# A change to a kernel

A Trainium2 kernel in raw Bass. Each change is traced through the code before it is run; then its result is given, and at the end why.

## The inputs

From the reference program:

~~~python
kernel_name = 'mk_adaln_d1_jaxref_r4_bde05e'
_drawn_inputs = setup_inputs
def setup_inputs(seed: int=0):
    np.random.seed(seed)
    _w = jnp.asarray
    def _L0_attn_setup():
        import jax, jax.numpy as jnp
        import numpy as np
        ROPE_THETA = 10000.0
        def _apply_rope(x, theta=ROPE_THETA):
            L, d_k = (x.shape[-2], x.shape[-1])
            inv_freq = 1.0 / theta ** (jnp.arange(0, d_k, 2, dtype=jnp.float32) / d_k)
            ang = jnp.arange(L, dtype=jnp.float32)[:, None] * inv_freq[None, :]
            ang = jnp.repeat(ang, 2, axis=-1)
            xr = x.reshape(x.shape[:-1] + (d_k // 2, 2))
            rot = jnp.stack((-xr[..., 1], xr[..., 0]), axis=-1).reshape(x.shape)
            return x * jnp.cos(ang) + rot * jnp.sin(ang)
        key = jax.random.key(seed)
        k1, k2, k3 = jax.random.split(key, 3)
        B, L, D = (2, 512, 512)
        std_qkv = np.sqrt(2.0 / (D + 3 * D)).astype(np.float32)
        std_o = np.sqrt(2.0 / (D + D)).astype(np.float32)
        return {'x': jax.random.normal(k1, (B, L, D), dtype=jnp.float32), 'W_qkv': jax.random.normal(k2, (3 * D, D), dtype=jnp.float32) * std_qkv, 'W_o': jax.random.normal(k3, (D, D), dtype=jnp.float32) * std_o}
    _L0_attn_in = _L0_attn_setup()
    def _L0_ffn_setup():
        import jax, jax.numpy as jnp
        import numpy as np
        TOP_K = 2
        key = jax.random.key(seed)
        k0, k1, k2, k3 = jax.random.split(key, 4)
        B, S, D, E, H = (4, 256, 512, 16, 256)
        x = jax.random.normal(k0, (B, S, D), jnp.float32) * 0.02
        Wg = jax.random.normal(k1, (E, D), jnp.float32) * 0.02
        balance_bias = jnp.zeros((E,), jnp.float32)
        W1 = jax.random.normal(k2, (E, D, H), jnp.float32) * 0.02
        W2 = jax.random.normal(k3, (E, H, D), jnp.float32) * 0.02
        return {'x': x, 'Wg': Wg, 'balance_bias': balance_bias, 'W1': W1, 'W2': W2}
    _L0_ffn_in = _L0_ffn_setup()
    _L0_c = _w((lambda *s: np.random.randn(*s).astype(np.float32) * 0.05)(4, 512))
    _L0_wmod = _w((lambda *s: np.random.randn(*s).astype(np.float32) * 0.05)(512, 6 * 512) * 512 ** (-0.5))
    _d = {'L0_attn_x': _L0_attn_in['x'], 'L0_attn_W_qkv': _L0_attn_in['W_qkv'], 'L0_attn_W_o': _L0_attn_in['W_o'], 'L0_ffn_Wg': _L0_ffn_in['Wg'], 'L0_ffn_balance_bias': _L0_ffn_in['balance_bias'], 'L0_ffn_W1': _L0_ffn_in['W1'], 'L0_ffn_W2': _L0_ffn_in['W2'], 'L0_c': _L0_c, 'L0_wmod': _L0_wmod}
    _x0 = _d['L0_attn_x']
    _d['L0_attn_x'] = jax.random.normal(jax.random.fold_in(jax.random.key(seed), 1), (4, 1024, 512), dtype=_x0.dtype)
    del _x0
    return _d
def setup_inputs(seed=0):
    import zlib
    import numpy as np
    out = dict(_drawn_inputs(seed))
    spreads = {'L0_ffn_balance_bias': (0.0, 0.8)}
    factors = {'L0_attn_W_qkv': 3.076,
     'L0_attn_W_o': 2.773,
     'L0_ffn_Wg': 4.448,
     'L0_ffn_W1': 4.239,
     'L0_ffn_W2': 4.152}
    for name, (base, spread) in spreads.items():
        noise = np.random.default_rng([zlib.crc32(name.encode()), seed]).standard_normal(out[name].shape)
        drawn = base * np.exp(spread * noise) if base else spread * noise
        out[name] = jnp.asarray(drawn.astype(out[name].dtype))
    for name, factor in factors.items():
        out[name] = (out[name] * factor).astype(out[name].dtype)
    return out
~~~

## The kernel

This version passes the check below. Parts that the changes do not touch are left out, as marked.

~~~python
import concourse.bass as bass
from concourse import mybir
from contextlib import ExitStack
B, L, D, H = 4, 1024, 512, 16
DH = D // H
E, F = 16, 256
P = 128
NT = L // P
TT = B * NT
C = D // P
HG = 4
G = H // HG
QC = 512
NQC = L // QC
EPS = 1e-5
SCALE = 1.0 / float(DH) ** 0.5
MROW = 3 * DH
STEPS = 24
GROUPS = B * G
BANKS = 7
PROBS = 4
PRIMED = 1
def project_step(i, t):
    return STEPS * (i - 1) + 3 * t - 13
def norm_step(b, t):
    return project_step(G * b, t) - 4
# ... lines 27 to 35 left out
PROJECT = {project_step(i, t): (i, t) for i in range(GROUPS) for t in range(NT)}
TURN = {step + 2: it for step, it in PROJECT.items()}
NORM_A = {norm_step(b, t): (b, t) for b in range(B) for t in range(NT)}
# ... lines 39 to 46 left out
SECOND = {second_step(b, t): (b, t) for b in range(B) for t in range(NT)}
SECOND_STAT = {step + 1: bt for step, bt in SECOND.items()}
SECOND_H = {step + 2: bt for step, bt in SECOND.items()}
SECOND_T = {step + 3: bt for step, bt in SECOND.items()}
SECOND_L = {step + 4: bt for step, bt in SECOND.items()}
# ... lines 52 to 63 stand in the diff
    i, n = divmod(step, STEPS)
    return sum(SUMS[n % 2::2]) * i + sum(SUMS[n % 2:n + 1:2])
# ... lines 66 to 69 left out
    if step in SCORE:
# ... lines 71 to 73 left out
        if step in table:
            major, minor = table[step]
            uses.append((kind, (2 if kind in ("max_turn", "den") else NT) * major + minor))
    if step in SCORE:
        uses.append(("max", NM * SCORE[step][0] + SCORE[step][1] + 1))
    if step in PROJECT:
# ... lines 80 to 83 left out
    handed, bank, before = [-1] * BANKS, {}, {}
    for k, use in enumerate(RING):
# ... lines 86 to 91 left out
        before[use] = handed[bank[use]]
        handed[bank[use]] = k
    return bank, before
BANK, BEFORE = place_uses()
SLOTS = -(-(2 * B * L + E * (P - 1)) // P)
assert SLOTS % 4 == 0
SA, CA, GA, SB, CB, GB = range(6)
MB_S, MB_C = 0, 1
def adaln_block(nc, x, w_qkv_t, w_o_t, wg_t, bal, w1, w2, c_t, w_mod, ident, masks, rope, k_ones,
                counts, tok_ids, earlier_t, out):
    f32, f32r, bf16 = mybir.dt.float32, mybir.dt.float32r, mybir.dt.bfloat16
    i32, u32 = mybir.dt.int32, mybir.dt.uint32
    ALU, ACT, AX = mybir.AluOpType, mybir.ActivationFunctionType, mybir.AxisListType
    ds = bass.ds
    mod_dram = nc.dram_tensor("mod_dram", [6, B, D], f32, kind="Internal").ap()
    w_dram = nc.dram_tensor("w_dram", [2, G, P, C, 384], f32, kind="Internal").ap()
# ... lines 108 to 111 left out
    with ctx:
        def sem(name):
            return ctx.enter_context(nc.semaphore(name))
# ... lines 115 to 120 left out
        ident_f = keep("ident_f", [P, P])
        logits = keep("logits", [P, TT, E])
        with ExitStack() as part:
            def sb(name, shape, dt=f32):
                return part.enter_context(nc.sbuf_tensor(name, shape, dt))
            w_parts = sb("w_parts", [P, 2, 2, C, 384], f32r)
            h_hi = sb("h_hi", [P, C, L], f32r)
            h_lo = sb("h_lo", [P, C, L], f32r)
            stack_t = sb("stack_t", [P, 2, 2, HG, L], f32r)
            parts = sb("parts", [P, 4, 2 * P], f32r)
            v_tok = sb("v_tok", [P, 2, NT, HG, DH])
            probs = sb("probs", [P, PROBS, 2, QC])
            prob_sum = sb("prob_sum", [P, 2, 2, QC])
            ones = sb("ones", [P, DH])
            y_t = sb("y_t", [P, G, L])
            w_out = sb("w_out", [P, G, D])
            w_gate = sb("w_gate", [P, C, E])
            trig = sb("trig", [P, 2, 2, NT, DH])
            masks_b = sb("masks_b", [P, 2, P], bf16)
            ident_b = sb("ident_b", [P, P], bf16)
# ... lines 141 to 147 stand in the diff
            h2 = sb("h2", [P, D])
            h2_t = sb("h2_t", [P, C, P])
            rope_a = sb("rope_a", [P, 2, 2 * P])
# ... lines 151 to 159 left out
            max_tok = sb("max_tok", [P, NT // 2, MROW + 2 * HG])
            c_sb = sb("c_sb", [P, C, B])
            c_exp = sb("c_exp", [P, C, B])
# ... lines 163 to 282 stand in the diff
                sem("stat_step"), sem("rstd_step"), sem("rstd_pow"), sem("rstd_ready"))
            stat_ready, x_hat_ready, h_scaled = sem("stat_ready"), sem("x_hat_ready"), sem("h_scaled")
            ht_ps, ht_hi, ht_lo = sem("ht_ps"), sem("ht_hi"), sem("ht_lo")
            qkv_ps, rope_terms, v_ready, roped = sem("qkv_ps"), sem("rope_terms"), sem("v_ready"), sem("roped")
# ... lines 287 to 301 left out
            x1_out, h2_out = sem("x1_out"), sem("h2_out")
            PIECES = 6
            stack_dram = nc.dram_tensor("stack_dram", [GROUPS * G, P, 4, 2 * P], f32, kind="Internal").ap()
            with nc.Block() as block:
# ... lines 306 to 316 stand in the diff
                    def load_x(b, t):
                        u = b * NT + t
# ... lines 319 to 337 stand in the diff
                                .then_inc(mod2_in, 16)
# ... lines 339 to 346 left out
                    def parts_to_dram(i, j):
                        sp.wait_ge(parts_lo, NT * i + 2 * j + 2)
                        sp.dma_start(stack_dram[G * i + j, :, :, :], parts[:, :, :].bitcast(f32)).then_inc(stack_out, 16)
                    def stack_parts(i, j):
# ... lines 351 to 356 stand in the diff
                        for k, pieces in enumerate(((0, 2), (1, 2), (0, 3))):
                            for s, piece in enumerate(pieces):
# ... lines 359 to 367 stand in the diff
                            load_x(*LOAD_X[step])
                        if step in LOAD_W:
                            load_w(LOAD_W[step])
# ... lines 371 to 387 left out
                def _(pe):
# ... lines 389 to 413 left out
                    def first_norm(b, t):
# ... lines 415 to 417 left out
                        for c in range(C):
                            mm = nc.tensor.transpose(ring[:, BANK[use], c * P:c * P + P],
                                                     x_hat[:, c * P:c * P + P], ident_f[:, :])
                        mm.then_inc(ht_ps, 1)
                    def project(i, t):
# ... lines 423 to 435 stand in the diff
                        mm.then_inc(qkv_ps, 1)
# ... lines 437 to 444 left out
                    def score_rows(i, m):
# ... lines 446 to 448 left out
                        diagonal = kc == qt // 4
# ... lines 450 to 455 stand in the diff
                                              stack_t[0:MROW, i % 2, 1, h, kc * 512:kc * 512 + width],
# ... lines 457 to 488 left out
                    def values(step):
# ... lines 490 to 494 left out
                            pe.wait_ge(v_ready, NT * (i + 1))
# ... lines 496 to 501 stand in the diff
                                                  start=first, stop=last)
                        mm.then_inc(pv_done, 1)
# ... lines 504 to 531 left out
                    def gate_logits(b, t):
# ... lines 533 to 535 left out
                        for c in range(C):
# ... lines 537 to 543 stand in the diff
                            score_rows(SCORE[step][0], SCORE[step][1])
# ... lines 545 to 565 left out
                def _(act):
                    def exponentials(step):
# ... lines 568 to 573 stand in the diff
                        bank = BANK["columns", 2 * step]
                        nc.scalar.activation(probs[:, step % PROBS, :, q0:QC], ring[:, bank:bank + 2, q0:QC], ACT.Exp)\
                            .then_inc(exp_ready, 1)
                    def normalise(b, t):
# ... lines 578 to 580 left out
                        act.wait_ge(rstd_ready, u + 1)
                        nc.scalar.activation(x_hat[:, :], x_in[:, u % 2, :], ACT.Identity, bias=rstd[:, u % 2, 2:3],
                                             scale=rstd[:, u % 2, 1:2]).then_inc(x_hat_ready, 1)
# ... lines 584 to 595 stand in the diff
                        act.wait_ge(h_scaled, C * (u + 1))
                        nc.scalar.copy(h_hi[:, :, t * P:t * P + P], turned).then_inc(ht_hi, 1)
# ... lines 598 to 604 left out
                    def high_parts(i, t):
# ... lines 606 to 611 left out
                        nc.scalar.copy(parts[:, 0:4:2, cols],
                                       ring[:, BANK[use], 0:2 * P].rearrange("p (s n) -> p s n", s=2)).then_inc(parts_hi, 1)
# ... lines 614 to 619 stand in the diff
                        nc.scalar.copy(stack_t[MROW:MROW + 2 * HG, i % 2, 0, :, half * QC:half * QC + QC],
                                       row.unsqueeze(1).to_broadcast([2 * HG, HG, QC])).then_inc(max_in, 1)
                    def take_output(i, qc):
# ... lines 623 to 628 stand in the diff
                        act.wait_ge(den_ps, 2 * i + qc + 1)
                        den = ring[:, BANK[use], :]
                        nc.scalar.activation(den, den, ACT.Ln).then_inc(den_log, 1)
                    def reciprocal(i, qc):
                        use = ("den", 2 * i + qc)
                        act.wait_ge(den_log, 2 * i + qc + 1)
                        den = ring[:, BANK[use], :]
                        nc.scalar.activation(den, den, ACT.Exp, scale=-1.0).then_inc(den_exp, 1)
# ... lines 637 to 643 left out
                    def take_logits(b, t):
# ... lines 645 to 656 stand in the diff
                            high_parts(*TURN[step])
# ... lines 658 to 671 left out
                def _(dve):
# ... lines 673 to 783 left out
                    def second_normalise(b, t):
# ... lines 785 to 791 left out
                        nc.vector.scalar_tensor_tensor(out=h2[:, :], in0=x1[:, u % 2, :],
                                                       scalar=mean_var2[:, u % 2, 0:1], in1=mod_b[:, MB_C, :],
                                                       op0=ALU.subtract, op1=ALU.mult).then_inc(x_hat2, 1)
                        dve.wait_ge(rstd2_ready, u + 1)
                        dve.wait_ge(x_hat2, u + 1)
# ... lines 797 to 803 stand in the diff
                            maximum(SCORE[step][0], SCORE[step][1])
# ... lines 805 to 825 left out
                def _(pool):
# ... lines 827 to 847 left out
                    def sum_probs(step):
# ... lines 849 to 863 left out
                        nc.gpsimd.tensor_tensor(total[:, :, q0:QC], then[:, :, q0:QC], now[:, :, q0:QC], ALU.add)\
                            .then_inc(summed[0], 1)
# ... lines 866 to 873 stand in the diff
                    def rope_sum(i, t):
                        u = NT * i + t
# ... lines 876 to 884 stand in the diff
                            gate_out_weights(*GATE_OUT[step])
                        if 0 <= step < STEPS * GROUPS and SUMS[step % STEPS] and step % 2 == 0:
# ... lines 887 to 890 left out
        with ExitStack() as part:
            def sb(name, shape, dt=f32):
                return part.enter_context(nc.sbuf_tensor(name, shape, dt))
# ... lines 894 to 907 left out
            with ExitStack() as inner:
# ... lines 909 to 943 left out
                tok_ps = inner.enter_context(nc.psum_tensor("tok_ps", [P, SLOTS], f32))
                with nc.Block() as block:
                    @block.sync
                    def _(sp):
                        sp.dma_start(bal_b[:, :], bal.to_broadcast([P, E])).then_inc(tab_in, 16)
                        sp.dma_start(count[:, :], counts).then_inc(tab_in, 16)
                        sp.dma_start(ids[:, :], tok_ids).then_inc(tab_in, 16)
                        sp.dma_start(earlier[:, :], earlier_t).then_inc(tab_in, 16)
                        for b in range(B):
                            sp.dma_start(gb_b[:, b, :], mod_dram[GB, b:b + 1, :].to_broadcast([P, D]))\
                                .then_inc(gb_in, 16)
                        sp.wait_ge(gb_in, 16 * B)
                    @block.scalar
                    def _(act):
                        act.wait_ge(tab_in, 64)
                        act.dma_start(w1_sb[:, :, :, :], w1).then_inc(w_in[0], 16)
                        act.dma_start(w2_sb[:, :, :, :], w2).then_inc(w_in[1], 16)
                        act.wait_ge(r_dve, 1)
                        nc.scalar.activation(score[:, :, :], z[:, :, :], ACT.Exp, scale=-1.0).then_inc(r_act, 1)
# ... lines 963 to 979 left out
                    def _(pool):
                        nc.gpsimd.memset(all_ones[:, :], 1.0).then_inc(filled, 1)
                        nc.gpsimd.memset(restart[:, :, :], 1.0).then_inc(filled, 1)
                        pool.wait_ge(pos_ready, 1)
                        pool.wait_ge(tab_in, 64)
                        for t in range(TT):
                            if t >= 4:
                                pool.wait_ge(ids_ps, t - 3)
                            nc.gpsimd.tensor_scalar(sel_row[:, t % 4, 1, :], count[:, :], row_f[:, t, 1:2], None,
                                                    ALU.is_equal)\
                                .then_inc(row_selected, 1)
# ... lines 991 to 1215 left out
                    def _(sp):
                        for t in range(EARLY):
                            if t % 2 == 0:
                                sp.wait_ge(y_read, PRIMED + 4 * (t // 2 + 1))
                            sp.dma_start(x_early[:, t, :], x1_dram[t, :, :]).then_inc(early_in, 16)
                        sp.wait_ge(early_in, 16 * EARLY)
# ... lines 1222 to 1231 left out
                def _(sp):
                    for t in range(TT):
                        k = t % DEPTH
                        if t >= DEPTH:
                            sp.wait_ge(out_s[k], 16 * (t // DEPTH))
                        sp.dma_start(y_pair[:, k, :, :],
                                     y_dram[2 * P * t:2 * P * t + 2 * P, :].rearrange("(p n) d -> p n d", n=2)).then_inc(y_in[k], 16)
                        if t >= EARLY:
                            sp.dma_start(x_late[:, t - EARLY, :], x1_dram[t, :, :]).then_inc(late_in[k], 16)
                @block.scalar
                def _(act):
                    for t in range(TT + 2):
                        if t < TT:
                            k = t % DEPTH
                            act.wait_ge(y_in[k], 16 * (t // DEPTH + 1))
                            nc.scalar.activation(y_pair[:, k, 1, :], y_pair[:, k, 1, :], ACT.Copy, scale=weight[:, t, 1:2])\
                                .then_inc(m_b, 1)
                        if t >= 2:
                            u = t - 2
                            act.wait_ge(m_x, u + 1)
                            act.dma_start(out_tiles[u, :, :], y_pair[:, u % DEPTH, 0, :]).then_inc(out_s[u % DEPTH], 16)
                    for k in range(DEPTH):
                        act.wait_ge(out_s[k], 16 * (TT // DEPTH))
                @block.vector
                def _(dve):
                    for t in range(TT):
                        k = t % DEPTH
                        y = y_pair[:, k, 0, :]
                        dve.wait_ge(m_b, t + 1)
                        nc.vector.scalar_tensor_tensor(out=y, in0=y, scalar=weight[:, t, 0:1], in1=y_pair[:, k, 1, :],
                                                       op0=ALU.mult, op1=ALU.add).then_inc(m_w, 1)
                        dve.wait_ge(m_w, t + 1)
                        nc.vector.tensor_tensor(y, y, gb_b[:, t // NT, :], ALU.mult).then_inc(m_g, 1)
                        dve.wait_ge(m_g, t + 1)
                        if t >= EARLY:
                            dve.wait_ge(late_in[k], 16 * ((t - EARLY) // DEPTH + 1))
                        x_at = x_early[:, t, :] if t < EARLY else x_late[:, t - EARLY, :]
                        nc.vector.tensor_tensor(y, y, x_at, ALU.add).then_inc(m_x, 1)
def _constants(np):
    ident = np.eye(P, dtype=np.float32)
    later = np.triu(np.ones((P, P), np.float32), 1) * np.float32(-1e30)
    masks = np.ascontiguousarray(np.stack([later, later.T], 1))
# ... lines 1274 to 1276 left out
    rope = np.stack([np.concatenate([cos, cos], 1), np.concatenate([-sin, sin], 1)])
    rope = rope.astype(np.float32).reshape(2, 1, NT, P, DH) * np.array([SCALE, 1.0], np.float32).reshape(1, 2, 1, 1, 1)
    rope = np.ascontiguousarray(rope.transpose(3, 0, 1, 2, 4))
    k_ones = np.zeros((P, HG), np.float32)
# ... lines 1281 to 1286 left out
    earlier = np.triu(np.ones((P, P), np.float32), 1)
    return dict(ident=ident, masks=masks, rope=rope, k_ones=k_ones, counts=rows(P),
                tok_ids=tok_ids, earlier_t=earlier)
# ... lines 1290 to 1296 left out
        w_qkv_t=chunks(w.T), w_o_t=chunks(i["L0_attn_W_o"].T), wg_t=chunks(i["L0_ffn_Wg"].T),
# ... lines 1298 to 1300 left out
        c_t=chunks(i["L0_c"].T), w_mod=chunks(i["L0_wmod"].reshape(D, 6, D)))
# ... lines 1302 to 1315 left out
~~~

## The check

Each version is built for the chip and then run in the instruction-level simulator with its race detector on. The run must end, and the outputs must be finite and agree with the reference within bounds. A version can fail by a data race, a semaphore race, a deadlock, NaN or inf, wrong values, a read of memory that it has not written, or a refusal by the build. The simulator fills memory that was never written with NaN and refuses most reads of bytes that still belong to an earlier tile.

## Change 1, to the kernel above

~~~diff
--- before.py
+++ after.py
@@ -52,12 +52,18 @@
 STACK_OUT = {step: (i, t // 2) for step, (i, t) in TURN.items() if t % 2}
 STACK_IN = {step + 1: ij for step, ij in STACK_OUT.items()}
 LOAD_X = {step - 2: bt for step, bt in NORM_A.items()}
-LOAD_W = {project_step(i, 0) - (10 if i else 5): i for i in range(GROUPS)}
-LOAD_MOD1 = {norm_step(b, 0) - 4: b for b in range(B)}
+LOAD_W = {project_step(i, 0) - 10: i for i in range(2, GROUPS)}
 LOAD_MOD2 = {STEPS * (G * b + G - 1): b for b in range(B)}
 GATE_OUT = {step + 8 + n: (b, n) for step, b in LOAD_MOD2.items() for n in range(2)}
 LOAD_RES = {step - 2: bt for step, bt in SECOND.items()}
-FIRST_STEP, LAST_STEP = min(LOAD_MOD1), max(SECOND_L)
+FIRST_STEP, LAST_STEP = min(LOAD_X), max(SECOND_L)
+MOD_COL = norm_step(0, 0) + 1
+SPLIT = {MOD_COL: 0, -33: 1, -29: 2, -24: 3}
+SPLIT_OUT = {-32: 0, -27: 1, -23: 2, -17: 3}
+MOD_LOAD = {-36: 2, -35: 3, -26: 4, -20: 5}
+MOD_ROW = {-30: 2, -25: 3, -19: 4, -13: 5}
+MOD_OUT = {step + 2: k for step, k in MOD_ROW.items()}
+FIXED = {-35 + 3 * n: (0, n) for n in range(1 + HG)} | {-9 + 2 * n: (1, n) for n in range(1 + HG)}
 TIMELINE = range(FIRST_STEP, LAST_STEP + 1)
 SUMS = [0 if kt == 0 else 2 if kt == 1 and qc == 0 else 1 for qc, kt, hp in PAIRS]
 def sums_upto(step):
@@ -141,7 +147,7 @@
             k_ones_sb = sb("k_ones_sb", [P, HG])
             neg_half = sb("neg_half", [P, 1])
             mod_b = sb("mod_b", [P, 2, D])
-            mod_col = sb("mod_col", [P, 2, 2, C])
+            mod_col = sb("mod_col", [P, 2, C, B])
             x_in = sb("x_in", [P, 2, D])
             x_hat = sb("x_hat", [P, D])
             x1 = sb("x1", [P, 2, D])
@@ -163,120 +169,29 @@
             c_den = sb("c_den", [P, C, B])
             ring = part.enter_context(nc.psum_tensor("ring", [P, BANKS, 512], f32))
             y_ps = part.enter_context(nc.psum_tensor("y_ps", [P, QC], f32))
-            raw_w = y_t[:, :, :].rearrange("p g l -> p (g l)")[:, 0:2 * 1536].rearrange("p (c n) -> p c n", c=2)
-            w_hi_stage = w_parts[:, :, :, :, :].rearrange("p a k c n -> p (a k c n)")\
-                .rearrange("p (c n) -> p c n", c=C)
-            w_lo_stage = [buf[:, :, :].rearrange("p c l -> p (c l)")[:, 0:2 * 1536].rearrange("p (c n) -> p c n", c=2)
-                          for buf in (h_hi, h_lo)]
-            raw_mod = [probs[:, 0:2, :, :].rearrange("p a b q -> p (a b) q"),
-                       prob_sum[:, :, :, :].rearrange("p a b q -> p (a b) q")]
-            mod_row = [x_in[0:B, 0, :], x_in[0:B, 1, :], x1[0:B, 0, :], x_hat[0:B, :], x1[0:B, 1, :], h2[0:B, :]]
-            mod_sign, mod_size = y_t[0:B, G - 1, QC:L], h2_t[0:B, :, :].rearrange("p c n -> p (c n)")
-            masks_f = rope_a[:, 0, :].rearrange("p (k n) -> p k n", k=2)
-            const_in = sem("const_in")
-            raw_w_in, w_split_hi, w_split = sem("raw_w_in"), sem("w_split_hi"), sem("w_split")
+            flat = lambda ap: ap.rearrange("p a b -> p (a b)")
+            by_chunk = lambda ap: ap.rearrange("p (c n) -> p c n", c=C)
+            y_flat, probs_flat = flat(y_t[:, :, :]), flat(probs[:, :, :, :].rearrange("p a b q -> p a (b q)"))
+            stage = [flat(stack_t[:, 1, s, :, :]) for s in range(2)]
+            raw_w = [by_chunk(ap) for ap in (y_flat[:, 0:1536], y_flat[:, 1536:3072], probs_flat[:, 2048:3584],
+                                             flat(w_out[:, :, :])[:, 0:1536])]
+            w_hi = [w_parts[:, 0, 0, :, :], w_parts[:, 1, 0, :, :], by_chunk(stage[0][:, 0:1536]),
+                    by_chunk(stage[1][:, 0:1536])]
+            w_lo = [w_parts[:, 0, 1, :, :], w_parts[:, 1, 1, :, :], by_chunk(stage[0][:, 1536:3072]),
+                    by_chunk(stage[1][:, 1536:3072])]
+            raw_mod = [by_chunk(probs_flat[:, 0:2048]),
+                       by_chunk(flat(prob_sum[:, :, :, :].rearrange("p a b q -> p a (b q)")))]
+            mod_row = {GA: x1[0:B, 0, :], SB: x1[0:B, 1, :], CB: flat(h2_t[0:B, :, :]), GB: y_t[0:B, G - 1, 0:QC]}
+            mod_sign, mod_size = mod_b[0:B, 1, :], h2[0:B, :]
+            masks_f = mod_b[:, 0, 0:2 * P].rearrange("p (k n) -> p k n", k=2)
+            c_in, ident_in, const_in = sem("c_in"), sem("ident_in"), sem("const_in")
+            raw_w_in = [sem(f"raw_w_in{g}") for g in range(G)]
+            w_split_hi, w_split, w_split_out = sem("w_split_hi"), sem("w_split"), sem("w_split_out")
             raw_mod_in = [sem("raw_mod_in0"), sem("raw_mod_in1")]
-            const_ready, w_lo_out, w_hi_out = sem("const_ready"), sem("w_lo_out"), sem("w_hi_out")
+            masks_ready, fixed_rows = sem("masks_ready"), sem("fixed_rows")
             silu_step, mod_ps, mod_step, mod_ready, mod_out = (
                 sem("silu_step"), sem("mod_ps"), sem("mod_step"), sem("mod_ready"), sem("mod_out"))
-            with nc.Block() as block:
-                @block.sync
-                def _(sp):
-                    for k, (dst, src) in enumerate([(ident_f[:, :], ident), (masks_f[:, :, :], masks),
-                                                    (trig[:, :, :, :, :], rope), (k_ones_sb[:, :], k_ones),
-                                                    (w_out[:, :, :], w_o_t), (w_gate[:, :, :], wg_t),
-                                                    (c_sb[:, :, :], c_t)]):
-                        sp.dma_start(dst, src).then_inc(const_in, 16)
-                    for k in range(6):
-                        if k >= 2:
-                            sp.wait_ge(mod_ps, k - 1)
-                        sp.dma_start(raw_mod[k % 2], w_mod[:, :, k, :]).then_inc(raw_mod_in[k % 2], 16)
-                    for k in range(6):
-                        sp.wait_ge(mod_ready, k + 1)
-                        sp.dma_start(mod_dram[k, :, :], mod_row[k]).then_inc(mod_out, 16)
-                    sp.wait_ge(mod_out, 96)
-                @block.gpsimd
-                def _(pool):
-                    nc.gpsimd.memset(neg_half[:, :], -0.5).then_inc(const_ready, 1)
-                    nc.gpsimd.memset(ones[:, :], 1.0).then_inc(const_ready, 1)
-                    for half in range(2):
-                        if half:
-                            pool.wait_ge(w_split, 1)
-                        pool.dma_start(raw_w, w_qkv_t[:, 2 * half:2 * half + 2, :]).then_inc(raw_w_in, 16)
-                        pool.wait_ge(w_split_hi, half + 1)
-                        nc.gpsimd.tensor_tensor(w_lo_stage[half], raw_w,
-                                                w_hi_stage[:, 2 * half:2 * half + 2, :].bitcast(f32),
-                                                ALU.subtract).then_inc(w_split, 1)
-                @block.scalar
-                def _(act):
-                    nc.scalar.preload_act_table_set("natural_log_exp_and_others")
-                    act.wait_ge(const_in, 112)
-                    nc.scalar.activation(c_exp[:, :, :], c_sb[:, :, :], ACT.Exp, scale=-1.0).then_inc(silu_step, 1)
-                    for half in range(2):
-                        act.wait_ge(raw_w_in, 16 * (half + 1))
-                        nc.scalar.copy(w_hi_stage[:, 2 * half:2 * half + 2, :], raw_w).then_inc(w_split_hi, 1)
-                    act.wait_ge(w_split, 2)
-                    for half in range(2):
-                        for g in range(G):
-                            act.dma_start(w_dram[1, g, :, 2 * half:2 * half + 2, :],
-                                          w_lo_stage[half][:, :, 384 * g:384 * g + 384].bitcast(f32)).then_inc(w_lo_out, 16)
-                    for g in range(G):
-                        act.dma_start(w_dram[0, g, :, :, :],
-                                      w_hi_stage[:, :, 384 * g:384 * g + 384].bitcast(f32)).then_inc(w_hi_out, 16)
-                @block.vector
-                def _(dve):
-                    nc.vector.memset(max_tok[:, :, :], 0.0).then_inc(const_ready, 1)
-                    for parity in range(2):
-                        nc.vector.memset(stack_t[MROW:P, parity, 0, :, :].bitcast(u32), 0).then_inc(const_ready, 1)
-                    dve.wait_ge(const_in, 112)
-                    nc.vector.tensor_copy(masks_b[:, :, :], masks_f[:, :, :]).then_inc(const_ready, 1)
-                    nc.vector.tensor_copy(ident_b[:, :], ident_f[:, :]).then_inc(const_ready, 1)
-                    dve.wait_ge(silu_step, 1)
-                    nc.vector.tensor_scalar_add(c_den[:, :, :], c_exp[:, :, :], 1.0).then_inc(silu_step, 1)
-                    dve.wait_ge(silu_step, 2)
-                    nc.vector.reciprocal(c_exp[:, :, :], c_den[:, :, :]).then_inc(silu_step, 1)
-                    dve.wait_ge(silu_step, 3)
-                    nc.vector.tensor_tensor(c_den[:, :, :], c_exp[:, :, :], c_sb[:, :, :], ALU.mult)\
-                        .then_inc(silu_step, 1)
-                    for h in range(HG):
-                        for parity in range(2):
-                            nc.vector.tensor_copy(stack_t[MROW:P, parity, 1, h, :],
-                                                  k_ones_sb[MROW:P, h:h + 1].to_broadcast([P - MROW, L]))\
-                                .then_inc(const_ready, 1)
-                    step = 0
-                    for k in range(6):
-                        dve.wait_ge(mod_ps, k + 1)
-                        row, ps = mod_row[k], ring[0:B, k % 2, :]
-                        if k in (CA, CB):
-                            nc.vector.tensor_scalar_add(row, ps, 1.0).then_inc(mod_ready, 1)
-                        elif k in (SA, SB):
-                            nc.vector.tensor_copy(row, ps).then_inc(mod_ready, 1)
-                        else:
-                            if step:
-                                dve.wait_ge(mod_ready, k)
-                            sign, size = mod_sign, mod_size
-                            nc.vector.tensor_scalar(sign, ps, 0.0, 2.0, ALU.is_ge, ALU.mult).then_inc(mod_step, 1)
-                            nc.vector.tensor_scalar(size, ps, -1.0, None, ALU.mult).then_inc(mod_step, 1)
-                            step += 2
-                            dve.wait_ge(mod_step, step)
-                            nc.vector.scalar_tensor_tensor(out=size, in0=size, scalar=0.25, in1=ps,
-                                                           op0=ALU.max, op1=ALU.max).then_inc(mod_step, 1)
-                            step += 1
-                            dve.wait_ge(mod_step, step)
-                            nc.vector.scalar_tensor_tensor(out=row, in0=sign, scalar=-1.0, in1=size,
-                                                           op0=ALU.add, op1=ALU.mult).then_inc(mod_ready, 1)
-                @block.tensor
-                def _(pe):
-                    pe.wait_ge(silu_step, 4)
-                    for k in range(6):
-                        pe.wait_ge(raw_mod_in[k % 2], 16 * (k // 2 + 1))
-                        if k >= 2:
-                            pe.wait_ge(mod_ready, k - 1)
-                        for c in range(C):
-                            mm = nc.tensor.matmul(ring[0:B, k % 2, :], c_den[:, c, :], raw_mod[k % 2][:, c, :],
-                                                  start=(c == 0), stop=(c == C - 1))
-                        mm.then_inc(mod_ps, 1)
-            mod1_in, mod2_in = sem("mod1_in"), sem("mod2_in")
+            mod2_in = sem("mod2_in")
             w_parts_in = [sem("w_parts_in0"), sem("w_parts_in1")]
             x_in_s = [sem("x_in0"), sem("x_in1")]
             stat_step, rstd_step, rstd_pow, rstd_ready = (
@@ -306,11 +221,9 @@
                 @block.sync
                 def _(sp):
                     def load_w(i):
-                        if i == 0:
-                            sp.wait_ge(w_lo_out, 16 * 2 * G)
-                            sp.wait_ge(w_hi_out, 16 * G)
-                        if i >= 2:
-                            sp.wait_ge(qkv_ps, NT * (i - 1))
+                        if i == 2:
+                            sp.wait_ge(w_split_out, 16 * 2 * G)
+                        sp.wait_ge(qkv_ps, NT * (i - 1))
                         for k in range(2):
                             sp.dma_start(w_parts[:, i % 2, k, :, :].bitcast(f32), w_dram[k, i % G, :, :, :])\
                                 .then_inc(w_parts_in[i % 2], 16)
@@ -319,19 +232,15 @@
                         if u >= 2:
                             sp.wait_ge(x_hat_ready, u - 1)
                         sp.dma_start(x_in[:, u % 2, :], x_tiles[u, :, :]).then_inc(x_in_s[u % 2], 16)
-                    def load_mod1(b):
-                        if b >= 2:
-                            sp.wait_ge(h_scaled, C * NT * (b - 1))
-                        for k in (SA, CA):
-                            sp.dma_start(mod_col[:, b % 2, k, :], mod_dram[k, b, :].rearrange("(c p) -> p c", p=P),
-                                         allow_slow_non_contiguous=True)\
-                                .then_inc(mod1_in, 16)
                     def load_mod2(b):
                         if b:
                             sp.wait_ge(h2_ready, b * NT)
                             sp.wait_ge(o_ps, b * NT)
                             sp.wait_ge(x1_out, 16 * b * NT)
-                            sp.dma_start(w_out[:, :, :], w_o_t).then_inc(w_out_in, 16)
+                        else:
+                            sp.wait_ge(mod_out, 64)
+                            sp.wait_ge(w_split, G)
+                        sp.dma_start(w_out[:, :, :], w_o_t).then_inc(w_out_in, 16)
                         sp.dma_start(x1[:, 1, :], mod_dram[GA, b:b + 1, :].to_broadcast([P, D])).then_inc(gate_in, 16)
                         for k, row in ((MB_S, SB), (MB_C, CB)):
                             sp.dma_start(mod_b[:, k, :], mod_dram[row, b:b + 1, :].to_broadcast([P, D]))\
@@ -351,6 +260,8 @@
                         sp.wait_ge(stack_out, 16 * (G * i + j + 1))
                         if i >= 2:
                             sp.wait_ge(st_ps, STEPS * (i - 2) + (12 + 4 * j if j < 2 else STEPS))
+                        if i == 1 and j == 0:
+                            sp.wait_ge(w_split_out, 16 * 2 * G)
                         if G * i + j >= 2:
                             sp.wait_ge(stack_in[j % 2], 16 * PIECES * (2 * i + j // 2))
                         cols = slice(2 * P * j, 2 * P * j + 2 * P)
@@ -359,9 +270,26 @@
                                 sp.dma_start(stack_t[DH * k:DH * k + DH, i % 2, s, :, cols].bitcast(f32),
                                              stack_dram[G * i + j, :, piece, :].rearrange("(h d) n -> d h n", d=DH))\
                                     .then_inc(stack_in[j % 2], 16)
+                    def load_mod(k):
+                        if k >= 2:
+                            sp.wait_ge(mod_ps, k - 1)
+                        sp.dma_start(raw_mod[k % 2], w_mod[:, :, k, :]).then_inc(raw_mod_in[k % 2], 16)
+                    def mod_row_out(k):
+                        sp.wait_ge(mod_ready, k + 1)
+                        sp.dma_start(mod_dram[k, :, :], mod_row[k]).then_inc(mod_out, 16)
+                    sp.dma_start(c_sb[:, :, :], c_t).then_inc(c_in, 16)
+                    load_mod(SA)
+                    sp.dma_start(ident_f[:, :], ident).then_inc(ident_in, 16)
+                    load_mod(CA)
                     for step in TIMELINE:
-                        if step in LOAD_MOD1:
-                            load_mod1(LOAD_MOD1[step])
+                        if step == FIRST_STEP + 1:
+                            for dst, src in ((trig[:, :, :, :, :], rope), (masks_f, masks), (k_ones_sb[:, :], k_ones),
+                                             (w_gate[:, :, :], wg_t)):
+                                sp.dma_start(dst, src).then_inc(const_in, 16)
+                        if step in MOD_LOAD:
+                            load_mod(MOD_LOAD[step])
+                        if step in MOD_OUT:
+                            mod_row_out(MOD_OUT[step])
                         if step in LOAD_MOD2:
                             load_mod2(LOAD_MOD2[step])
                         if step in LOAD_X:
@@ -423,13 +351,15 @@
                         use = ("project", NT * i + t)
                         if i % G == 0:
                             pe.wait_ge(ht_lo, i // G * NT + t + 1)
-                        if t == 0:
-                            pe.wait_ge(w_parts_in[i % 2], 32 * (i // 2 + 1))
+                        if t == 0 and i < 2:
+                            pe.wait_ge(w_split, i + 1)
+                        elif t == 0:
+                            pe.wait_ge(w_parts_in[i % 2], 32 * (i // 2))
                         bank_free(use)
-                        w_hi, w_lo = w_parts[:, i % 2, 0, :, :], w_parts[:, i % 2, 1, :, :]
+                        hi, lo = w_parts[:, i % 2, 0, :, :], w_parts[:, i % 2, 1, :, :]
                         cols = slice(t * P, t * P + P)
                         products = [(lhs, rhs, c) for c in range(C)
-                                    for lhs, rhs in ((h_hi, w_hi), (h_hi, w_lo), (h_lo, w_hi))]
+                                    for lhs, rhs in ((h_hi, hi), (h_hi, lo), (h_lo, hi))]
                         for k, (lhs, rhs, c) in enumerate(products):
                             mm = nc.tensor.matmul(ring[:, BANK[use], 0:384], lhs[:, c, cols], rhs[:, c, :],
                                                   start=(k == 0), stop=(k == len(products) - 1))
@@ -450,6 +380,8 @@
                         if qt % 2 == 0 and h == 0 and kc == 0:
                             j = qt // 2
                             pe.wait_ge(stack_in[j % 2], 16 * PIECES * (2 * i + j // 2 + 1))
+                        if i == 0 and m == 0:
+                            pe.wait_ge(masks_ready, 2)
                         bank_free(use)
                         mm = nc.tensor.matmul(ring[:, BANK[use], 0:width],
                                               stack_t[0:MROW, i % 2, 0, h, qt * P:qt * P + P],
@@ -496,6 +428,8 @@
                         pe.wait_ge(exp_ready, step + 1)
                         if first and (i or qc):
                             pe.wait_ge(y_ready, 2 * i + qc)
+                        elif n == 1:
+                            pe.wait_ge(mod_ready, 6)
                         for h in range(HG):
                             mm = nc.tensor.matmul(y_ps[DH * h:DH * h + DH, q0:QC], v_tok[:, i % 2, kt, h, :],
                                                   probs[:, (step - 1 + h // 2) % PROBS, h % 2, q0:QC],
@@ -537,7 +471,30 @@
                             mm = nc.tensor.matmul(ring[:, BANK[use], 0:E], h2_t[:, c, :], w_gate[:, c, :],
                                                   start=(c == 0), stop=(c == C - 1))
                         mm.then_inc(logit_ps, 1)
+                    def modulation_columns(k):
+                        if k == 0:
+                            pe.wait_ge(silu_step, 4)
+                        pe.wait_ge(raw_mod_in[k], 16)
+                        for d in range(C):
+                            for c in range(C):
+                                at = (C * k + d) * B
+                                mm = nc.tensor.matmul(y_ps[:, at:at + B], raw_mod[k][:, c, d * P:d * P + P], c_den[:, c, :],
+                                                      start=(c == 0), stop=(c == C - 1))
+                        mm.then_inc(mod_ps, 1)
+                    def modulation_row(k):
+                        pe.wait_ge(raw_mod_in[k % 2], 16 * (k // 2 + 1))
+                        pe.wait_ge(mod_ready, k)
+                        for c in range(C):
+                            mm = nc.tensor.matmul(y_ps[0:B, :], c_den[:, c, :], raw_mod[k % 2][:, c, :],
+                                                  start=(c == 0), stop=(c == C - 1))
+                        mm.then_inc(mod_ps, 1)
+                    pe.wait_ge(ident_in, 16)
                     for step in TIMELINE:
+                        if step == MOD_COL:
+                            modulation_columns(SA)
+                            modulation_columns(CA)
+                        if step in MOD_ROW:
+                            modulation_row(MOD_ROW[step])
                         if 0 <= step < STEPS * GROUPS:
                             score_columns(step)
                         if step in SCORE:
@@ -568,6 +525,9 @@
                         qc, kt, hp = PAIRS[step % STEPS]
                         q0 = max(0, kt * P - qc * QC)
                         act.wait_ge(st_ps, step + 1)
+                        if step == 0:
+                            act.wait_ge(mod_ps, 6)
+                            act.wait_ge(w_split, G)
                         if step >= PROBS:
                             act.wait_ge(pv_done, (step - PROBS) // 2 + 1)
                             act.wait_ge(summed[step % 2], sums_reading(step - PROBS))
@@ -584,12 +544,12 @@
                     def first_norm(b, t):
                         u = b * NT + t
                         turned = ring[:, BANK["norm", u], :].rearrange("p (c n) -> p c n", c=C)
-                        if t == 0:
-                            act.wait_ge(mod1_in, 32 * (b + 1))
+                        if u == 0:
+                            act.wait_ge(mod_ready, 2)
                         act.wait_ge(ht_ps, u + 1)
                         for c in range(C):
                             nc.scalar.activation(turned[:, c, :], turned[:, c, :], ACT.Identity,
-                                                 bias=mod_col[:, b % 2, SA, c:c + 1], scale=mod_col[:, b % 2, CA, c:c + 1])\
+                                                 bias=mod_col[:, SA, c, b:b + 1], scale=mod_col[:, CA, c, b:b + 1])\
                                 .then_inc(h_scaled, 1)
                         if b:
                             act.wait_ge(qkv_ps, NT * (G * b - 1) + t + 1)
@@ -614,6 +574,8 @@
                     def rows_of_max(i, half):
                         use = ("max_turn", 2 * i + half)
                         act.wait_ge(max_ps, 2 * i + half + 1)
+                        if i < 2 and half == 0:
+                            act.wait_ge(fixed_rows, (1 + HG) * (i + 1))
                         if i >= 2:
                             act.wait_ge(st_ps, STEPS * (i - 1))
                         row = ring[MROW:MROW + 2 * HG, BANK[use], :]
@@ -623,6 +585,8 @@
                         act.wait_ge(pv_done, STEPS // 2 * i + (NT // 2 if qc == 0 else STEPS // 2))
                         if i >= G:
                             act.wait_ge(o_ps, (i // G - 1) * NT + (qc + 1) * (NT // 2))
+                        if i == G - 1 and qc == 0:
+                            act.wait_ge(mod_out, 64)
                         nc.scalar.copy(y_t[:, i % G, qc * QC:qc * QC + QC], y_ps[:, :]).then_inc(y_ready, 1)
                     def logarithm(i, qc):
                         use = ("den", 2 * i + qc)
@@ -645,12 +609,25 @@
                         use = ("logits", b * NT + t)
                         act.wait_ge(logit_ps, b * NT + t + 1)
                         nc.scalar.copy(logits[:, b * NT + t, :], ring[:, BANK[use], 0:E]).then_inc(logit_ready, 1)
-                    act.wait_ge(w_lo_out, 16 * 2 * G)
+                    def load_raw_w(g):
+                        act.dma_start(raw_w[g], w_qkv_t[:, :, 384 * g:384 * g + 384]).then_inc(raw_w_in[g], 16)
+                    def high_weights(g):
+                        act.wait_ge(raw_w_in[g], 16)
+                        nc.scalar.copy(w_hi[g], raw_w[g]).then_inc(w_split_hi, 1)
+                    load_raw_w(0)
+                    nc.scalar.preload_act_table_set("natural_log_exp_and_others")
+                    act.wait_ge(c_in, 16)
+                    nc.scalar.activation(c_exp[:, :, :], c_sb[:, :, :], ACT.Exp, scale=-1.0).then_inc(silu_step, 1)
                     for step in TIMELINE:
                         if 0 <= step < STEPS * GROUPS:
                             exponentials(step)
                         if step in NORM_B:
                             normalise(*NORM_B[step])
+                        if step in SPLIT:
+                            high_weights(SPLIT[step])
+                        if step == MOD_COL:
+                            for g in range(1, G):
+                                load_raw_w(g)
                         if step in NORM_C:
                             first_norm(*NORM_C[step])
                         if step in TURN:
@@ -797,7 +774,56 @@
                         nc.vector.scalar_tensor_tensor(out=h2[:, :], in0=h2[:, :],
                                                        scalar=rstd2[:, u % 2, 1:2], in1=mod_b[:, MB_S, :],
                                                        op0=ALU.mult, op1=ALU.add).then_inc(h2_ready, 1)
+                    def low_weights(g):
+                        dve.wait_ge(w_split_hi, g + 1)
+                        nc.vector.tensor_tensor(w_lo[g], raw_w[g], w_hi[g].bitcast(f32), ALU.subtract).then_inc(w_split, 1)
+                    def modulation_columns(k):
+                        dve.wait_ge(mod_ps, CA + 1)
+                        ps = y_ps[:, C * B * k:C * B * k + C * B].rearrange("p (c b) -> p c b", b=B)
+                        if k == CA:
+                            nc.vector.tensor_scalar_add(mod_col[:, k, :, :], ps, 1.0).then_inc(mod_ready, 1)
+                        else:
+                            nc.vector.tensor_copy(mod_col[:, k, :, :], ps).then_inc(mod_ready, 1)
+                    def modulation_row(k):
+                        dve.wait_ge(mod_ps, k + 1)
+                        row, ps = mod_row[k], y_ps[0:B, :]
+                        if k == CB:
+                            nc.vector.tensor_scalar_add(row, ps, 1.0).then_inc(mod_ready, 1)
+                        elif k == SB:
+                            nc.vector.tensor_copy(row, ps).then_inc(mod_ready, 1)
+                        else:
+                            step = 0 if k == GA else 3
+                            if k == GB:
+                                dve.wait_ge(mod_ready, k)
+                            sign, size = mod_sign, mod_size
+                            nc.vector.tensor_scalar(sign, ps, 0.0, 2.0, ALU.is_ge, ALU.mult).then_inc(mod_step, 1)
+                            nc.vector.tensor_scalar(size, ps, -1.0, None, ALU.mult).then_inc(mod_step, 1)
+                            dve.wait_ge(mod_step, step + 2)
+                            nc.vector.scalar_tensor_tensor(out=size, in0=size, scalar=0.25, in1=ps,
+                                                           op0=ALU.max, op1=ALU.max).then_inc(mod_step, 1)
+                            dve.wait_ge(mod_step, step + 3)
+                            nc.vector.scalar_tensor_tensor(out=row, in0=sign, scalar=-1.0, in1=size,
+                                                           op0=ALU.add, op1=ALU.mult).then_inc(mod_ready, 1)
+                    nc.vector.memset(max_tok[:, :, :], 0.0)
+                    dve.wait_ge(silu_step, 1)
+                    nc.vector.tensor_scalar_add(c_den[:, :, :], c_exp[:, :, :], 1.0).then_inc(silu_step, 1)
+                    dve.wait_ge(silu_step, 2)
+                    nc.vector.reciprocal(c_exp[:, :, :], c_den[:, :, :]).then_inc(silu_step, 1)
+                    dve.wait_ge(silu_step, 3)
+                    nc.vector.tensor_tensor(c_den[:, :, :], c_exp[:, :, :], c_sb[:, :, :], ALU.mult)\
+                        .then_inc(silu_step, 1)
                     for step in TIMELINE:
+                        if step == MOD_COL:
+                            modulation_columns(SA)
+                            modulation_columns(CA)
+                        if step in SPLIT:
+                            low_weights(SPLIT[step])
+                        if step == MOD_COL + 2:
+                            dve.wait_ge(const_in, 64)
+                            nc.vector.tensor_copy(masks_b[:, :, :], masks_f).then_inc(masks_ready, 1)
+                            nc.vector.tensor_copy(ident_b[:, :], ident_f[:, :]).then_inc(masks_ready, 1)
+                        if step in MOD_ROW:
+                            modulation_row(MOD_ROW[step])
                         if 0 <= step - 1 < STEPS * GROUPS and SUMS[(step - 1) % STEPS] and step % 2 == 0:
                             sum_probs(step - 1)
                         if step in SCORE:
@@ -866,8 +892,7 @@
                     def gate_out_weights(b, n):
                         if n == 0:
                             pool.wait_ge(gate_in, 16 * (b + 1))
-                            if b:
-                                pool.wait_ge(w_out_in, 16 * b)
+                            pool.wait_ge(w_out_in, 16 * (b + 1))
                         part = w_out[:, 2 * n:2 * n + 2, :]
                         nc.gpsimd.tensor_tensor(part, part, x1[:, 1:2, :].to_broadcast([P, 2, D]), ALU.mult)\
                             .then_inc(w_out_gated, 1)
@@ -876,9 +901,32 @@
                         pool.wait_ge(rope_terms, 3 * (u + 1))
                         nc.gpsimd.tensor_tensor(rope_a[:, t % 2, :], rope_a[:, t % 2, :], rope_b[:, :], ALU.add)\
                             .then_inc(roped, 1)
+                    def weights_out(g):
+                        pool.wait_ge(w_split, g + 1)
+                        for k, split in enumerate((w_hi, w_lo)):
+                            pool.dma_start(w_dram[k, g, :, :, :], split[g].bitcast(f32)).then_inc(w_split_out, 16)
+                    def fix_rows(step, parity, n):
+                        pool.wait_ge(rstd_ready, sum(s <= step for s in NORM_A))
+                        pool.wait_ge(roped, sum(s < step for s in PROJECT))
+                        if (parity, n) == (1, 0):
+                            pool.wait_ge(w_split_out, 16 * 2 * G)
+                        if n == 0:
+                            nc.gpsimd.memset(stack_t[MROW:P, parity, 0, :, :].bitcast(u32), 0).then_inc(fixed_rows, 1)
+                        else:
+                            pool.wait_ge(const_in, 64)
+                            nc.gpsimd.tensor_copy(stack_t[MROW:P, parity, 1, n - 1, :],
+                                                  k_ones_sb[MROW:P, n - 1:n].to_broadcast([P - MROW, L]))\
+                                .then_inc(fixed_rows, 1)
+                        pool.wait_ge(fixed_rows, (1 + HG) * parity + n + 1)
+                    nc.gpsimd.memset(neg_half[:, :], -0.5)
+                    nc.gpsimd.memset(ones[:, :], 1.0)
                     for step in TIMELINE:
                         if step in NORM_A:
                             first_deviation(*NORM_A[step])
+                        if step in SPLIT_OUT:
+                            weights_out(SPLIT_OUT[step])
+                        if step in FIXED:
+                            fix_rows(step, *FIXED[step])
                         if step in SECOND_STAT:
                             second_deviation(*SECOND_STAT[step])
                         if step in GATE_OUT:
~~~

### Trace

1. The diff, hunk by hunk.
- Tables: `LOAD_W` starts at i=2; `LOAD_MOD1` goes; new `MOD_COL`, `SPLIT`, `SPLIT_OUT`, `MOD_LOAD`, `MOD_ROW`, `MOD_OUT`, `FIXED`.
- `mod_col` becomes `[P, 2, C, B]`.
- The preamble block is removed; new aliases `raw_w`, `w_hi`, `w_lo`, `stage`, `raw_mod`, `mod_row`, `mod_sign`, `mod_size`, `masks_f`; new semaphores.
- SP: `load_w`, `load_mod2`, `stack_parts` waits; new `load_mod`, `mod_row_out`, constant loads.
- PE: waits in `project`, `score_rows`, `values`; modulation matmuls into `y_ps`.
- ACT: new waits; `load_raw_w`, `high_weights`.
- DVE: `low_weights`, modulation evacuation, mask copies, `max_tok` memset.
- Pool: `weights_out`, `fix_rows`, memsets of `neg_half` and `ones`.

2. Step numbers. `project_step(0,t) = 3t-37`, `norm_step(0,t) = 3t-41`, so `MOD_COL = -40` and `FIRST_STEP = -43`. `project_step(1,t) = 3t-13`. `TURN` for i=0 runs -35 to -14, for i=1 from -11. `STACK_IN(1,0)` is -7. `LOAD_W(2)` is 1 and `LOAD_MOD2(0)` is 72.

3. Operand legality. The matmuls take f32 `raw_mod` and `c_den`, as the removed block did. `low_weights` writes f32r on DVE with both inputs starting at partition 0. Pool's DMA uses `bitcast(f32)` to an f32 DRAM tensor, so no cast. Pool's `stack_t[MROW:P]` starts at partition 96 and lies in SBUF. No operand breaks a printed rule.

4. `y_ps` in `modulation_columns`. Eight groups write columns `at = 0, 4, …, 28` of one bank, one after another. Each `start` clears bits but leaves data, and no earlier group accumulates afterwards, which agrees with the Trainium skill, "PSUM — Partial Sum Buffer". DVE waits `mod_ps >= CA + 1 = 2`, so it reads after both sets. Row k waits `mod_ready >= k`; k=2 follows both column reads. `values` at n==1 waits `mod_ready >= 6`. The layout `(C*k+d)*B` equals DVE's `C*B*k + c*B + b`, matching `mod_col[:, k, c, b]`.

5. `raw_mod` reloads. `load_mod(k)` waits `mod_ps >= k-1`: k=2 waits 1, after SA has read `raw_mod[0]`; k=3 waits 2; k=5 waits 4, after row 3 read `raw_mod[1]`. Could `raw_mod_in[0] >= 16` be met by the wrong load? The second load is issued only after PE has passed that wait. One DMA per semaphore is in flight.

6. Aliases in `probs`, `prob_sum`, `y_t`, `w_out`.
- `raw_mod[0]` is `probs` 0:2048, `raw_w[2]` is 2048:3584; they are disjoint, and `exponentials(0)` waits `mod_ps >= 6` and `w_split >= 4`.
- `prob_sum` writers sit behind the exponentials in the algorithm; their waits are left out.
- `raw_w[0..1]` take `y_flat` 0:3072 and `mod_row[GB]` takes 3072:3584. `take_output(3,0)` writes that range and waits `mod_out >= 64`, the total of four row DMAs.
- `w_out` is reloaded at step 72 behind `w_split >= G`, and Pool now waits `16*(b+1)`, which counts the new b=0 load.

7. `stage` in `stack_t[:, 1]`. Writers are ACT and DVE at -29 and -24; readers are DVE's `low_weights` and Pool's DMAs. Overwriters: `fix_rows(1,0)` waits `w_split_out >= 128` (4 groups × 2 × 16), `stack_parts(1,0)` waits the same, and `rows_of_max(1,0)` waits `fixed_rows >= 10`. `load_w(2)` waits 128 and `qkv_ps >= 8` before overwriting `w_parts[:,0]`. `load_w(3)` follows on SP after that wait. The PE count `32*(i//2)` gives 32 for i=2,3 and 224 for i=15, seven loads per parity.

8. `masks_f` against `mod_sign`. They are `mod_b[:,0,0:256]` and `mod_b[0:B,1,:]`, disjoint. `load_mod2(0)` overwrites both behind `mod_out >= 64`, which follows DVE's rows. `masks_ready` is waited on by PE before the first score, long before step 72 in the chain.

9. Deadlock candidates in `fix_rows`. At step -35, `rstd_ready >= 3` (NORM_A at -41, -38, -35) and `roped >= 1` (project at -37). `first_deviation` is printed ahead of `fix_rows` in the same step. Does Pool issue `rope_sum(0,0)` before -35, and who increments `rstd_ready`? Both lines are left out. The strict `s < step` fits a rope sum issued in its projection's own step, behind `fix_rows`. On the printed waits, PE row 2 at -30 needs `load_mod(2)` at -36, which needs only `mod_ps >= 1` from -40; `low_weights(1)` at -33 needs ACT's same-step copy, whose DMA was issued at -40. No printed cycle forms.

10. Orderings lost with the removed block. The old block ended before the main block began, which ordered every constant.
- `ident_f`: PE waits `ident_in`. DVE's `tensor_copy(ident_b, ident_f)` waits only `const_in >= 64`. Is it covered transitively? DVE waited `mod_ps >= 2` at -40, and PE increments that after `pe.wait_ge(ident_in, 16)`. That chain closes it.
- `trig`: the rope terms are on DVE by Pool's `rope_terms` wait being fed from elsewhere; the first projection is at -37, after DVE's `const_in` wait at -38. The reader itself is left out.
- `w_gate`: PE waits `masks_ready >= 2`, which follows `const_in`.
- `k_ones_sb`: `fix_rows` waits `const_in >= 64`.

11. The three memsets now carry no increment: `memset(max_tok, 0.0)` on DVE, `memset(neg_half, -0.5)` and `memset(ones, 1.0)` on Pool. Is there a completion signal that covers them? For `max_tok`, DVE later waits on its own `silu_step >= 2`, raised by a later DVE instruction; the DVE queue is strict FIFO per the PSUM page cited in step 4. For `ones`, Pool waits on its own `fixed_rows` many times before PE needs it. For `neg_half`, the likely reader is `first_deviation(0,0)` at -41, the first Pool work in the timeline. Its body is left out. The printed Pool lines hold no wait on a Pool-raised semaphore between the memset and step -41, and waits on DVE statistics say nothing about the memset. The Trainium skill, "GPSIMD Engine Reference", states that consecutive Pool instructions are no barrier and that completion gates only what waits on the semaphore. The stale read it warns of is across cores; a `[P,1]` operand is read by the core that wrote it. An earlier self-wait such as `rstd_step` could lie in the hidden lines. The printed code shows a same-engine write with its former ordering removed and none added.

12. Weighing. Apart from `prob_sum`, the aliases, counts and PSUM uses traced above close on printed lines, and the value layout is consistent. Of the places that stay open, two weigh most. The first is the `neg_half` memset, whose ordering went with the removed block, near the first Pool instruction; if no self-wait precedes its reader, the race detector meets it on every schedule at step -41. The second is the `roped` wait in `fix_rows`, met later at -35 and consistent with the printed counts. Every other same-engine dependency in this kernel carries an explicit wait, including `pool.wait_ge(fixed_rows, …)`, so the unsignalled memset stands out. The forecast is a data race on `neg_half`, with a pass the next most likely result.

Verdict before the run: it fails with a data race (chance of passing: 42 in 100).

### Result

The version passed the check. It also gave the right result on a Trainium2 chip.

## Why change 1 passed

A near version failed with a data race:

~~~text
PsumBankConflict: PSUM bank conflict (core 0): DVE READ(y_ps) and the earlier PE WRITE(y_ps) both use PSUM bank 7, partitions 0-31, and nothing orders them: the earlier instruction is PE instruction #25 and engine DVE is only synchronized with PE instructions through #16.
Prior Instruction I-1159 :  PE Matmult out=[dt.float32@y_ps_set+24:[[512, 128], [1, 4]]] in=[dt.float32@c_den_set:[[16, 128], [1, 4]], dt.float32@prob_sum_set+256:[[2048, 128], [1, 128]]] start_tensor_calc=True stop_tensor_calc=False tile_size=(128, 128) tile_position=(0, 0) 
[cut]
~~~

From that version to this one:

~~~diff
--- before.py
+++ after.py
@@ -64,5 +64,5 @@
 MOD_ROW = {-30: 2, -25: 3, -19: 4, -13: 5}
 MOD_OUT = {step + 2: k for step, k in MOD_ROW.items()}
-FIXED = {-35 + 3 * n: (0, n) for n in range(1 + HG)} | {-9 + 3 * n: (1, n) for n in range(1 + HG)}
+FIXED = {-35 + 3 * n: (0, n) for n in range(1 + HG)} | {-9 + 2 * n: (1, n) for n in range(1 + HG)}
 TIMELINE = range(FIRST_STEP, LAST_STEP + 1)
 SUMS = [0 if kt == 0 else 2 if kt == 1 and qc == 0 else 1 for qc, kt, hp in PAIRS]
@@ -779,5 +779,5 @@
                         nc.vector.tensor_tensor(w_lo[g], raw_w[g], w_hi[g].bitcast(f32), ALU.subtract).then_inc(w_split, 1)
                     def modulation_columns(k):
-                        dve.wait_ge(mod_ps, k + 1)
+                        dve.wait_ge(mod_ps, CA + 1)
                         ps = y_ps[:, C * B * k:C * B * k + C * B].rearrange("p (c b) -> p c b", b=B)
                         if k == CA:
@@ -906,5 +906,7 @@
                         for k, split in enumerate((w_hi, w_lo)):
                             pool.dma_start(w_dram[k, g, :, :, :], split[g].bitcast(f32)).then_inc(w_split_out, 16)
-                    def fix_rows(parity, n):
+                    def fix_rows(step, parity, n):
+                        pool.wait_ge(rstd_ready, sum(s <= step for s in NORM_A))
+                        pool.wait_ge(roped, sum(s < step for s in PROJECT))
                         if (parity, n) == (1, 0):
                             pool.wait_ge(w_split_out, 16 * 2 * G)
@@ -916,4 +918,5 @@
                                                   k_ones_sb[MROW:P, n - 1:n].to_broadcast([P - MROW, L]))\
                                 .then_inc(fixed_rows, 1)
+                        pool.wait_ge(fixed_rows, (1 + HG) * parity + n + 1)
                     nc.gpsimd.memset(neg_half[:, :], -0.5)
                     nc.gpsimd.memset(ones[:, :], 1.0)
@@ -924,5 +927,5 @@
                             weights_out(SPLIT_OUT[step])
                         if step in FIXED:
-                            fix_rows(*FIXED[step])
+                            fix_rows(step, *FIXED[step])
                         if step in SECOND_STAT:
                             second_deviation(*SECOND_STAT[step])
~~~

The tightest place is the new use of `y_ps`. PE writes the SA columns (0 to 15) and then the CA columns (16 to 31) into one bank, raising `mod_ps` once per set. DVE reads each set in `modulation_columns`. The deciding rule comes from the Trainium skill, "PSUM — Partial Sum Buffer": a TensorE write and a VectorE read on the same bank and quadrant collide even at disjoint columns, so the guard goes by bank, not by address. The line that keeps it right is `dve.wait_ge(mod_ps, CA + 1)`: DVE reads nothing until `mod_ps` is 2 and both sets are complete.

The near version had `dve.wait_ge(mod_ps, k + 1)`, so the SA read started at `mod_ps >= 1`. The message fits this: DVE was synchronized with PE only through #16, the last of the 16 matmuls (4 × 4) of SA, since #25 is 16 + 2 × 4 + 1, the first matmul of CA's third group. The unordered write #25, `I-1159`, targets `y_ps_set+24` and reads `prob_sum_set+256`. That is k=CA, d=2, `at = (4 + 2) * 4 = 24`, c=0, with `raw_mod[1]` lying in `prob_sum`. The bank's later reuse is held by `pe.wait_ge(mod_ready, k)` and `pe.wait_ge(mod_ready, 6)`. The version also gave the right result on a chip.

The trace in hindsight. Step 12 went wrong; step 11 described the printed lines correctly and left the question open. Step 11 says of the reader of `neg_half` "Its body is left out", yet step 12 forecasts "a data race on `neg_half`". It assumed, unchecked, that no Pool self-wait precedes that reader, and so rested the verdict on unseen lines. The risks that could be judged on printed lines had closed, and the places left open (`neg_half`, the `roped` wait, `trig`, `prob_sum`) turned on lines left out, which pointed to a pass. Step 11 had itself noted that each core reads the partitions it wrote, so the cross-core hazard does not apply as long as the unprinted reader starts at partition 0, as the memset does. What orders the memset for the detector is not printed; likely a wait in `first_deviation`.

Step 4 quoted the deciding wait, "so it reads after both sets", but did not name the bank collision it prevents. Step 12's "Every other same-engine dependency in this kernel carries an explicit wait" was not checkable with those parts left out. The step numbers and semaphore counts in steps 2 to 9 recount correctly.

To carry over. When several matmul groups write disjoint columns of one PSUM bank and quadrant, check that the evacuating engine waits for the last group there, not just its own, or that PE waits for the evacuation before it writes the next group. A suspected race whose reader's waits are not printed should be ranked below the risks that close on printed lines.
